# A change to a kernel

A Trainium2 kernel in raw Bass. Each change is traced through the code before it is run; then its result is given, and at the end why.

## The inputs

The reference program's inputs, by name, type and shape:

~~~text
x: float32 [2, 1024, 256]
cond_8: float32 [2, 8]
L0_cond_W_base: float32 [256, 256]
L0_cond_b_base: float32 [256]
L0_cond_As: float32 [8, 16, 256]
L0_cond_Bs: float32 [8, 256, 16]
L1_cond_weight: float32 [8, 256, 256]
L1_cond_mask: float32 [256, 256]
L1_cond_bias: float32 [256]
L2_cond_skill_gate: float32 [8, 256, 1024]
L2_cond_skill_up: float32 [8, 256, 1024]
L2_cond_skill_down: float32 [8, 1024, 256]
L2_cond_shared_gate: float32 [256, 1024]
L2_cond_shared_up: float32 [256, 1024]
L2_cond_shared_down: float32 [1024, 256]
L3_cond_W_up: float32 [8, 512, 256]
L3_cond_b_up: float32 [8, 512]
L3_cond_W_gate: float32 [8, 512, 256]
L3_cond_b_gate: float32 [8, 512]
L3_cond_W_down: float32 [8, 256, 512]
L3_cond_b_down: float32 [8, 256]
~~~

## The kernel

This version passes the check below. Parts that the changes do not touch are left out, as marked.

~~~python
from contextlib import ExitStack
import concourse.bass as bass
from concourse import mybir
F32 = mybir.dt.float32
F32R = mybir.dt.float32r
U32 = mybir.dt.uint32
ALU = mybir.AluOpType
ACT = mybir.ActivationFunctionType
P = 128
MOVE = 512
LORA_SCALING = 32.0 / 16.0
MOE_SCALE = 1.0 / 12.0
def cond_residual_stack(nc, x, cond, w_base, b_base, lora_a, lora_b, l1_w, l1_mask, l1_bias,
                        moe_gate, moe_up, moe_down, sh_gate, sh_up, sh_down,
                        w_up, b_up, w_gate, b_gate, w_down, b_down, out):
    B, T, D = x.shape
    G = cond.shape[1]
    R = lora_a.shape[1]
    KD = D // P
    TB = T // P
    CH = T // MOVE
    TC = MOVE // P
# ... lines 23 to 26 left out
    PASSES = 3
    L3U = w_up.shape[1] // P
    G2U = PASSES * UPP
    UNIT0 = [0, G2U, 2 * G2U, 2 * G2U + L3U, 2 * G2U + 2 * L3U]
    END = [CH * u for u in UNIT0[1:]]
    assert (KD, CH, B, L3U, QPP, G * R) == (2, 2, 2, UPQ, 2, P)
    SLOT = 3 * 16
    x_t = x.rearrange("b (t p) d -> p b t d", p=P)
    out_t = out.rearrange("b (t p) d -> p b t d", p=P)
    with ExitStack() as ctx:
        def sb(name, shape, dt=F32):
            return ctx.enter_context(nc.sbuf_tensor(name, shape, dt))
        def sem(name):
            return ctx.enter_context(nc.semaphore(name))
        x_f = sb("x_f", [P, KD, B * T])
        x_hi = sb("x_hi", [P, KD, B * T], F32R)
        x_lo = sb("x_lo", [P, KD, B * T], F32R)
        x_nat = sb("x_nat", [P, B, TB, D])
        g_f = sb("g_f", [P, 2, MOVE])
# ... lines 46 to 49 left out
        raw_dn = sb("raw_dn", [P, QPP, UPQ, D])
        gu_hi = sb("gu_hi", [P, 2, 2 * KD, P], F32R)
        gu_lo = sb("gu_lo", [P, 2, 2 * KD, P], F32R)
        dn_hi = sb("dn_hi", [P, 2, D], F32R)
# ... lines 54 to 62 stand in the diff
        as_nat = sb("as_nat", [P, D])
        as_w = sb("as_w", [P, B, D])
        wb = sb("wb", [P, KD, D])
        mask_nat = sb("mask_nat", [P, KD, D])
        mask_t = sb("mask_t", [P, KD, D])
        w0i = sb("w0i", [P, KD, B, D])
        w1it = sb("w1it", [P, KD, B, D])
        m_hi = sb("m_hi", [P, B, KD, D], F32R)
        m_lo = sb("m_lo", [P, B, KD, D], F32R)
        b0_col = sb("b0_col", [P, KD])
        b1_col = sb("b1_col", [P, KD])
# ... lines 74 to 79 stand in the diff
        top_e = sb("top_e", [P, B, 8])
        r_sum = sb("r_sum", [P, B])
        r_inv = sb("r_inv", [P, B])
# ... lines 83 to 85 left out
        w_pass = sb("w_pass", [P, B, PASSES])
# ... lines 87 to 89 left out
        banks = [ctx.enter_context(nc.psum_tensor(f"bank{n}", [P, MOVE], F32)) for n in range(8)]
        acc = banks[0:4]
        act_ps, lin_ps = banks[4], banks[5]
# ... lines 93 to 109 stand in the diff
            sem(n) for n in ("r_max", "r_idx", "r_neg", "r_exp", "r_inv_ok", "r_p", "r_s2", "r_w"))
        guhi_ok, gulo_ok, dnhi_ok, dnlo_ok = (sem(n) for n in ("guhi_ok", "gulo_ok", "dnhi_ok", "dnlo_ok"))
        act_mm, lin_mm, g_ok, h_ok, hhi_ok, hlo_ok, down_mm = (
            sem(n) for n in ("act_mm", "lin_mm", "g_ok", "h_ok", "hhi_ok", "hlo_ok", "down_mm"))
        acc_out = sem("acc_out")
        x3_hi, x3_lo = sem("x3_hi"), sem("x3_lo")
        l3_tp, l3_ok = sem("l3_tp"), sem("l3_ok")
        out_tp = [sem(f"out_tp{n}") for n in range(2)]
        out_ok = [sem(f"out_ok{n}") for n in range(2)]
        stored = sem("stored")
# ... lines 120 to 127 stand in the diff
        def _(sp):
            for n in range(G // 2):
                sp.dma_start(l1_nat[:, 2 * n:2 * n + 2, :, :].rearrange("p g k d -> p (g k) d"),
                             l1_w[2 * n:2 * n + 2, :, :].rearrange("g (k p) d -> p (g k) d", p=P)
                             ).then_inc(s_l1[n], 16)
            def load_quad(slot, gate, up, down):
                cols = slice(slot * QW, (slot + 1) * QW)
                for a, w in ((0, gate), (1, up)):
                    sp.dma_start(raw_gu[:, slot, a, :, :],
# ... lines 137 to 145 stand in the diff
                    sp.dma_start(l3_ug[:, b, a, :, :],
                                 w[bass.ds(e, 1), :, :].rearrange("o (j p) d -> p (o j) d", p=P)
                                 ).then_inc(s_l3[b], 16)
                sp.dma_start(l3_dn[:, b, :, :],
                             w_down[bass.ds(e, 1), :, :].rearrange("o (m p) h -> p (o m) h", p=P)
                             ).then_inc(s_l3[b], 16)
                with nc.allow_non_contiguous_dma(reason="bias columns"):
                    for col, v in ((bu_col, b_up), (bg_col, b_gate), (bd_col, b_down)):
# ... lines 154 to 159 stand in the diff
            def freed(q):
                sp.wait_ge(gulo_ok, (q - QPP + 1) * UPQ)
                sp.wait_ge(dnlo_ok, (q - QPP + 1) * UPQ)
# ... lines 163 to 179 left out
            for b in range(B):
                for c in range(CH):
                    for n in range(2):
                        sp.wait_ge(out_ok[n], b * CH + c + 1)
                        t0 = c * TC + 2 * n
                        sp.dma_start(out_t[:, b, t0:t0 + 2, :], x_nat[:, b, t0:t0 + 2, :]).then_inc(stored, 16)
            sp.wait_ge(stored, 16 * B * CH * 2)
        @block.gpsimd
        def _(pool):
            nc.gpsimd.memset(ident[:, :], 0.0).then_inc(zeroed, 1)
# ... lines 190 to 195 stand in the diff
                                        ALU.subtract).then_inc(gulo_ok, 1)
                pool.wait_ge(dnhi_ok, v + 1)
                nc.gpsimd.tensor_tensor(dn_lo[:, slot, :], dn_src, dn_hi[:, slot, :].bitcast(F32),
                                        ALU.subtract).then_inc(dnlo_ok, 1)
            def x3_low(b):
                for c in range(CH):
                    for m in range(KD):
                        pool.wait_ge(x3_hi, (b * CH + c) * KD + m + 1)
# ... lines 204 to 220 left out
                             l3_w[:, b, j, 2 * KD * P:])
                    if b == 0 and j == 2:
                        x3_low(1)
# ... lines 224 to 258 stand in the diff
                    act.wait_ge(lin_mm, CH * v - CH)
                nc.scalar.activation(gu_hi[:, slot, :, :], src, ACT.Copy).then_inc(guhi_ok, 1)
            def split_dn(v, slot, src, loaded, count):
# ... lines 262 to 264 left out
                nc.scalar.activation(dn_hi[:, slot, :], src, ACT.Copy).then_inc(dnhi_ok, 1)
# ... lines 266 to 272 left out
            def l3_gu(b, j):
                split_gu(UNIT0[2 + b] + j, j % 2,
                         l3_w[:, b, j, 0:2 * KD * P].rearrange("p (a c) -> p a c", c=P),
# ... lines 276 to 294 stand in the diff
                act.wait_ge(h_ok, s + 1)
                if not isinstance(s, int) or s >= 2:
                    act.wait_ge(down_mm, s - 1)
                nc.scalar.activation(h_hi[:, c, :], h_f[:, c, :], ACT.Copy).then_inc(hhi_ok, 1)
            def l3_evac(b, j):
                half = 3 * P
                for n in range(2):
                    act.wait_ge(l3_tp, 2 * (b * L3U + j) + n + 1)
                    nc.scalar.activation(l3_w[:, b, j, n * half:(n + 1) * half], tp_ps[n][:, 0:half], ACT.Copy
                                         ).then_inc(l3_ok, 1)
            def x3_high(b, c):
                for m in range(KD):
# ... lines 307 to 317 stand in the diff
                                x3_high(begins, s - 1)
                        if c == 0:
                            if j + 1 < UPP:
                                l2_dn(p, j + 1)
                            elif last:
                                l3_dn(0, 0)
                            else:
                                l2_dn(p + 1, 0)
                        elif j + 2 < UPP:
                            l2_gu(p, j + 2)
                        elif last:
# ... lines 329 to 344 stand in the diff
                    for c in range(CH):
                        s = j * CH + c
                        step(CH * UNIT0[2 + b] + s, c, ACT.Silu, bu_col[:, b, j:j + 1])
                        if b == 0 and s < L3U:
# ... lines 349 to 351 left out
                        if b == 1 and 1 <= s <= CH:
                            out_copy(0, s - 1)
# ... lines 354 to 447 stand in the diff
                    mm.then_inc(made, 1)
            def down(s, u, slot, c, start, stop):
                pe.wait_ge(dnlo_ok, u + 1)
                pe.wait_ge(hhi_ok, s + 1)
                for m in range(KD):
                    for w in (dn_lo, dn_hi):
                        nc.tensor.matmul(acc[2 * m + c][:, :], w[:, slot, m * P:(m + 1) * P], h_hi[:, c, :],
                                         start=start and w is dn_lo, stop=False, skip_group_check=True)
                pe.wait_ge(hlo_ok, s + 1)
                for m in range(KD):
# ... lines 458 to 481 stand in the diff
                             (group is not None and group > 0 and i == 0) or (last and i == 2 * CH - 1))
                    if hook:
                        hook(i)
            def l3_transposes(b, j):
                if j == 0:
                    pe.wait_ge(s_l3[b], 48)
                blocks = [l3_ug[:, b, a, j, k * P:(k + 1) * P] for a in range(2) for k in range(KD)]
                blocks += [l3_dn[:, b, m, j * P:(j + 1) * P] for m in range(KD)]
                for n in range(2):
                    if b or j:
                        pe.wait_ge(l3_ok, 2 * (b * L3U + j) + n - 1)
                    for i in range(3):
                        mm = nc.tensor.transpose(tp_ps[n][:, i * P:(i + 1) * P], blocks[3 * n + i], ident[:, :])
                    mm.then_inc(l3_tp, 1)
            def out_transposes(b, c):
                pe.wait_ge(acc_out, KD * (CH * (B + b) + c + 1))
                for n in range(2):
                    if b * CH + c:
                        pe.wait_ge(out_ok[n], b * CH + c)
                    else:
                        pe.wait_ge(l3_ok, 2 * B * L3U)
                    for i in range(2):
                        t0 = b * T + (c * TC + 2 * n + i) * P
                        for m in range(KD):
                            mm = nc.tensor.transpose(tp_ps[n][:, i * D + m * P:i * D + (m + 1) * P],
                                                     x_f[:, m, t0:t0 + P], ident[:, :])
# ... lines 508 to 514 stand in the diff
                u0 = UNIT0[B + b]
                two_units(u0, b, group=B + b,
# ... lines 517 to 559 stand in the diff
            for b in range(B):
                nc.vector.tensor_scalar(top_p[:, b, :], top_e[:, b, 0:2], r_inv[:, b:b + 1], None, ALU.mult
                                        ).then_inc(r_p, 1)
            dve.wait_ge(r_p, B)
            nc.vector.tensor_tensor(r_sum[:, :], top_p[:, :, 0], top_p[:, :, 1], ALU.add).then_inc(r_s2, 1)
# ... lines 565 to 567 left out
            nc.vector.memset(w_pass[:, :, 0:1], 1.0).then_inc(r_w, 1)
            for b in range(B):
                nc.vector.tensor_scalar(w_raw[:, b, :], top_p[:, b, :], r_inv[:, b:b + 1], None, ALU.mult
                                        ).then_inc(r_w, 1)
            dve.wait_ge(r_w, 1 + B)
            nc.vector.tensor_scalar(w_part[:, :, :], w_raw[:, :, :], 1.0 - MOE_SCALE, None, ALU.mult).then_inc(r_w, 1)
# ... lines 574 to 613 stand in the diff
                if layer == 2:
                    nc.vector.scalar_tensor_tensor(out=h_f[:, c, :], in0=g_f[:, c, :], scalar=w, in1=lin_ps[:, :],
                                                   op0=ALU.mult, op1=ALU.mult).then_inc(h_ok, 1)
                else:
                    nc.vector.scalar_tensor_tensor(out=h_f[:, c, :], in0=lin_ps[:, :], scalar=w, in1=g_f[:, c, :],
                                                   op0=ALU.add, op1=ALU.mult).then_inc(h_ok, 1)
                dve.wait_ge(hhi_ok, s + 1)
                nc.vector.tensor_tensor(h_lo[:, c, :], h_f[:, c, :], h_hi[:, c, :].bitcast(F32), ALU.subtract
                                        ).then_inc(hlo_ok, 1)
            def take(group, b, c):
                dve.wait_ge(down_mm, END[group] - 1 + c)
                for m in range(KD):
# ... lines 626 to 628 left out
                    else:
                        nc.vector.scalar_tensor_tensor(out=x_f[:, m, tokens(b, c)], in0=acc[2 * m + c][:, :],
                                                       scalar=bd_col[:, b, m:m + 1], in1=x_f[:, m, tokens(b, c)],
                                                       op0=ALU.add, op1=ALU.add).then_inc(acc_out, 1)
            def out_copy(b, c):
                dve.wait_ge(out_tp[1], b * CH + c + 1)
                nc.vector.tensor_copy(x_nat[:, b, c * TC + 2:c * TC + 4, :].rearrange("p t d -> p (t d)"),
                                      tp_ps[1][:, :]).then_inc(out_ok[1], 1)
            def l2_units(b, p, first):
                with dve.Fori(first, UPP) as j:
# ... lines 639 to 645 stand in the diff
                step(END[0] + c, c, 2, w_pass[:, 1, 0:1])
            l2_units(1, 0, 1)
            with dve.Fori(1, PASSES) as p:
                l2_units(1, p, 0)
            for b in range(B):
                dve.wait_ge(s_bias[b], 48)
                for j in range(L3U):
                    for c in range(CH):
                        if j == 0:
                            take(1 + b, 1 - b, c)
                        step(CH * UNIT0[2 + b] + j * CH + c, c, 3, bg_col[:, b, j:j + 1])
                        if b == 1 and 1 <= j * CH + c <= CH:
# ... lines 658 to 665 stand in the diff
        'L3_cond_W_gate', 'L3_cond_b_gate', 'L3_cond_W_down', 'L3_cond_b_down']
def kernel(**inputs):
# ... lines 668 to 682 left out
~~~

## The check

Each version is built for the chip and then run in the instruction-level simulator with its race detector on. The run must end, and the outputs must be finite and agree with the reference within bounds. A version can fail by a data race, a semaphore race, a deadlock, NaN or inf, wrong values, a read of memory that it has not written, or a refusal by the build. The simulator fills memory that was never written with NaN and refuses most reads of bytes that still belong to an earlier tile.

## Change 1, to the kernel above

~~~diff
--- before.py
+++ after.py
@@ -54,9 +54,10 @@
         dn_lo = sb("dn_lo", [P, 2, D], F32R)
         l3_w = sb("l3_w", [P, B, L3U, 2 * KD * P + D])
         l1_nat = sb("l1_nat", [P, G, KD, D])
-        diag = sb("diag", [P, G, B, P])
+        diag = sb("diag", [P, G, P])
+        w1_nat = sb("w1_nat", [P, KD, D])
         l3_ug = l1_nat[:, :, :, :].rearrange("p (b a h) k d -> p b a (h k) d", b=B, a=2)
-        l3_dn = diag[:, :, :, :].rearrange("p (b m h) c q -> p b m (h c q)", b=B, m=KD)
+        l3_dn = sb("l3_dn", [P, B, KD, L3U * P])
         ident = sb("ident", [P, P])
         bs_nat = sb("bs_nat", [P, KD, G, R])
         bs_t = sb("bs_t", [P, D])
@@ -74,6 +75,7 @@
         b_eff = sb("b_eff", [P, B, KD])
         cond_r = sb("cond_r", [P, B, G])
         cond_er = sb("cond_er", [P, B])
+        lora_s = sb("lora_s", [P, B])
         top_v = sb("top_v", [P, B, 8])
         top_i = sb("top_i", [P, B, 8], U32)
         neg_m = sb("neg_m", [P, B])
@@ -93,17 +95,18 @@
         tp_ps = banks[6:8]
         s_cond, s_er, s_bs, s_as, s_wb, s_mask, s_b0, s_b1 = (
             sem(n) for n in ("cond_in", "er_in", "bs_in", "as_in", "wb_in", "mask_in", "b0_in", "b1_in"))
-        s_x = [sem(f"x_in{b}") for b in range(B)]
+        s_x = [[sem(f"x_in{b}{c}") for c in range(CH)] for b in range(B)]
         s_l1 = [sem(f"l1_in{n}") for n in range(G // 2)]
         s_raw = [sem(f"raw_in{n}") for n in range(QPP)]
         s_l3 = [sem(f"l3_in{b}") for b in range(B)]
         s_bias = [sem(f"l3_bias_in{b}") for b in range(B)]
-        zeroed, ident_ok, diag_ok, wbi_ok, asw_ok = (
-            sem(n) for n in ("zeroed", "ident_ok", "diag_ok", "wbi_ok", "asw_ok"))
+        zeroed, ident_ok, diag_ok, wbi_ok, loras_ok, asw_ok = (
+            sem(n) for n in ("zeroed", "ident_ok", "diag_ok", "wbi_ok", "loras_ok", "asw_ok"))
+        w1n_sum, w1n_masked, w1n_ok, w1t_tp = (sem(n) for n in ("w1n_sum", "w1n_masked", "w1n_ok", "w1t_tp"))
         bst_tp, bst_ok, maskt_tp, maskt_ok = (sem(n) for n in ("bst_tp", "bst_ok", "maskt_tp", "maskt_ok"))
         xt_tp, xt_hi, xt_lo = (sem(n) for n in ("xt_tp", "xt_hi", "xt_lo"))
-        w0_mm, w0_ok, w1_mm, w1_masked, w1_ok = (
-            sem(n) for n in ("w0_mm", "w0_ok", "w1_mm", "w1_masked", "w1_ok"))
+        w0_mm, w0_ok, w1_mm, w1_masked, w1_ok, w1b_ok, warm = (
+            sem(n) for n in ("w0_mm", "w0_ok", "w1_mm", "w1_masked", "w1_ok", "w1b_ok", "warm"))
         m_mm, mhi_ok, mlo_ok, be_mm, be_ok = (sem(n) for n in ("m_mm", "mhi_ok", "mlo_ok", "be_mm", "be_ok"))
         x2_mm, x2_f, x2_hi, x2_lo = (sem(n) for n in ("x2_mm", "x2_f", "x2_hi", "x2_lo"))
         r_max, r_idx, r_neg, r_exp, r_inv_ok, r_p, r_s2, r_w = (
@@ -120,8 +123,13 @@
         block = ctx.enter_context(nc.Block())
         def tokens(b, c):
             return slice(b * T + c * MOVE, b * T + (c + 1) * MOVE)
-        def x2_bank(b, c, m):
-            return banks[4 + 2 * c + m] if b == 0 else banks[2 * c + m]
+        def xt_bank(b, c, k):
+            return banks[2 * k + c] if b == 0 else tp_ps[k]
+        x2_bank = xt_bank
+        def m_bank(b):
+            return banks[5] if b == 0 else tp_ps[0]
+        def be_bank(b):
+            return banks[4] if b == 0 else tp_ps[1]
         def l2_unit(j):
             return j // UPQ, j % UPQ
         @block.sync
@@ -137,9 +145,14 @@
                                  w[:, cols].rearrange("(k p) c -> p k c", p=P)).then_inc(s_raw[slot], 16)
                 sp.dma_start(raw_dn[:, slot, :, :],
                              down[cols, :].rearrange("(j p) d -> p j d", p=P)).then_inc(s_raw[slot], 16)
+            def load_x(b):
+                for c in range(CH):
+                    sp.dma_start(x_nat[:, b, c * TC:(c + 1) * TC, :], x_t[:, b, c * TC:(c + 1) * TC, :]
+                                 ).then_inc(s_x[b][c], 16)
+            load_x(0)
             for slot in range(QPP):
                 load_quad(slot, sh_gate, sh_up, sh_down)
-            sp.dma_start(x_nat[:, 1, :, :], x_t[:, 1, :, :]).then_inc(s_x[1], 16)
+            load_x(1)
             def load_l3(b):
                 e = sp.value_load(top_i[0:1, b, 0:1], min_val=0, max_val=G - 1)
                 for a, w in ((0, w_up), (1, w_gate)):
@@ -154,6 +167,7 @@
                         sp.dma_start(col[:, b, :], v[bass.ds(e, 1), :].rearrange("o (j p) -> p (o j)", p=P)
                                      ).then_inc(s_bias[b], 16)
             sp.wait_ge(r_idx, B)
+            sp.wait_ge(w1n_sum, G)
             sp.wait_ge(w1_mm, KD)
             for b in range(B):
                 load_l3(b)
@@ -190,6 +204,11 @@
             pool.wait_ge(zeroed, 1)
             nc.gpsimd.affine_select(out=ident[:, :], in_=ident[:, :], compare_op=ALU.not_equal, fill=1.0,
                                     base=0, pattern=[[-1, P]], channel_multiplier=1).then_inc(ident_ok, 1)
+            pool.wait_ge(ident_ok, 1)
+            pool.wait_ge(s_cond, 16)
+            for g in range(G):
+                nc.gpsimd.tensor_scalar(diag[:, g, :], ident[:, :], cond_r[:, 1, g:g + 1], None, ALU.mult
+                                        ).then_inc(diag_ok, 1)
             def split_lo(v, slot, gu_src, dn_src):
                 pool.wait_ge(guhi_ok, v + 1)
                 nc.gpsimd.tensor_tensor(gu_lo[:, slot, :, :], gu_src, gu_hi[:, slot, :, :].bitcast(F32),
@@ -224,35 +243,55 @@
         @block.scalar
         def _(act):
             act.dma_start(cond_r[:, :, :], bass.AP(cond.tensor, 0, [[0, P], [G, B], [1, G]])).then_inc(s_cond, 16)
-            act.dma_start(mask_nat[:, :, :], l1_mask.rearrange("(k p) d -> p k d", p=P)).then_inc(s_mask, 16)
-            for k in range(KD):
-                act.dma_start(bs_nat[:, k, :, :], lora_b[:, k * P:(k + 1) * P, :].rearrange("e p r -> p e r")
-                              ).then_inc(s_bs, 16)
-            act.dma_start(as_nat[:, :], lora_a.rearrange("e r c -> (e r) c")).then_inc(s_as, 16)
             with nc.allow_non_contiguous_dma(reason="columns"):
                 for b in range(B):
                     act.dma_start(cond_er[:, b:b + 1], bass.AP(cond.tensor, b * G, [[1, G], [0, R], [1, 1]])
                                   ).then_inc(s_er, 16)
+            act.dma_start(as_nat[:, :], lora_a.rearrange("e r c -> (e r) c")).then_inc(s_as, 16)
+            for k in range(KD):
+                act.dma_start(bs_nat[:, k, :, :], lora_b[:, k * P:(k + 1) * P, :].rearrange("e p r -> p e r")
+                              ).then_inc(s_bs, 16)
+            act.dma_start(mask_nat[:, :, :], l1_mask.rearrange("(k p) d -> p k d", p=P)).then_inc(s_mask, 16)
+            act.dma_start(wb[:, :, :], w_base.rearrange("(k p) d -> p k d", p=P)).then_inc(s_wb, 16)
+            with nc.allow_non_contiguous_dma(reason="columns"):
                 act.dma_start(b0_col[:, :], b_base.rearrange("(k p) -> p k", p=P)).then_inc(s_b0, 16)
                 act.dma_start(b1_col[:, :], l1_bias.rearrange("(k p) -> p k", p=P)).then_inc(s_b1, 16)
-            act.dma_start(wb[:, :, :], w_base.rearrange("(k p) d -> p k d", p=P)).then_inc(s_wb, 16)
-            act.dma_start(x_nat[:, 0, :, :], x_t[:, 0, :, :]).then_inc(s_x[0], 16)
+            act.wait_ge(s_er, 32)
+            nc.scalar.activation(lora_s[:, :], cond_er[:, :], ACT.Copy, scale=LORA_SCALING).then_inc(loras_ok, 1)
+            act.wait_ge(loras_ok, 1)
+            act.wait_ge(s_as, 16)
+            for b in range(B):
+                nc.scalar.activation(as_w[:, b, :], as_nat[:, :], ACT.Copy, scale=lora_s[:, b:b + 1]
+                                     ).then_inc(asw_ok, 1)
+            act.wait_ge(bst_tp, 1)
+            nc.scalar.activation(bs_t[:, :], banks[5][:, 0:D], ACT.Copy).then_inc(bst_ok, 1)
+            act.wait_ge(maskt_tp, 1)
+            nc.scalar.activation(mask_t[:, :, :].rearrange("p k d -> p (k d)"), banks[4][:, :], ACT.Copy
+                                 ).then_inc(maskt_ok, 1)
             for b in range(B):
                 act.wait_ge(r_neg, b + 1)
                 nc.scalar.activation(top_e[:, b, :], top_v[:, b, :], ACT.Exp, bias=neg_m[:, b:b + 1],
                                      accum_out=r_sum[:, b:b + 1]).then_inc(r_exp, 1)
-            act.wait_ge(bst_tp, 1)
-            nc.scalar.activation(bs_t[:, :], tp_ps[0][:, 0:D], ACT.Copy).then_inc(bst_ok, 1)
-            act.wait_ge(maskt_tp, 1)
-            nc.scalar.activation(mask_t[:, :, :].rearrange("p k d -> p (k d)"), tp_ps[1][:, :], ACT.Copy
-                                 ).then_inc(maskt_ok, 1)
-            def xt_high(b):
-                for n in range(4):
-                    act.wait_ge(xt_tp, 4 * b + n + 1)
-                    nc.scalar.activation(x_hi[:, n // 2, tokens(b, n % 2)], banks[n][:, :], ACT.Copy
+            nc.scalar.activation(g_f[:, 0, 0:8], top_v[:, 0, :], ACT.Gelu_apprx_tanh).then_inc(warm, 1)
+            def xt_high(b, c):
+                for k in range(KD):
+                    act.wait_ge(xt_tp, (b * CH + c) * KD + k + 1)
+                    nc.scalar.activation(x_hi[:, k, tokens(b, c)], xt_bank(b, c, k)[:, :], ACT.Copy
                                          ).then_inc(xt_hi, 1)
-            xt_high(0)
-            xt_high(1)
+            def m_high(b):
+                act.wait_ge(m_mm, b + 1)
+                nc.scalar.activation(m_hi[:, b, :, :], m_bank(b)[:, :].rearrange("p (k d) -> p k d", k=KD),
+                                     ACT.Copy).then_inc(mhi_ok, 1)
+            def x2_high(b, c):
+                for m in range(KD):
+                    act.wait_ge(x2_f, (b * CH + c) * KD + m + 1)
+                    nc.scalar.activation(x_hi[:, m, tokens(b, c)], x_f[:, m, tokens(b, c)], ACT.Copy
+                                         ).then_inc(x2_hi, 1)
+            xt_high(0, 0)
+            act.wait_ge(w1t_tp, 1)
+            nc.scalar.activation(w1it[:, :, 0, :], banks[4][:, :].rearrange("p (k d) -> p k d", k=KD), ACT.Copy
+                                 ).then_inc(w1_ok, 1)
+            xt_high(0, 1)
             def split_gu(v, slot, src, loaded, count):
                 act.wait_ge(loaded, count)
                 if not isinstance(v, int) or v >= 2:
@@ -276,19 +315,14 @@
                          l3_ok, 2 * (b * L3U + j) + 2)
             def l3_dn(b, j):
                 split_dn(UNIT0[2 + b] + j, j % 2, l3_w[:, b, j, 2 * KD * P:], l3_ok, 2 * (b * L3U + j) + 2)
+            m_high(0)
             l2_gu(0, 0)
             l2_dn(0, 0)
+            x2_high(0, 0)
             l2_gu(0, 1)
-            for b in range(B):
-                act.wait_ge(m_mm, b + 1)
-                nc.scalar.activation(m_hi[:, b, :, :], banks[4 + b][:, :].rearrange("p (k d) -> p k d", k=KD),
-                                     ACT.Copy).then_inc(mhi_ok, 1)
-            for b in range(B):
-                for c in range(CH):
-                    for m in range(KD):
-                        act.wait_ge(x2_f, (b * CH + c) * KD + m + 1)
-                        nc.scalar.activation(x_hi[:, m, tokens(b, c)], x_f[:, m, tokens(b, c)], ACT.Copy
-                                             ).then_inc(x2_hi, 1)
+            x2_high(0, 1)
+            start = [lambda: m_high(1), lambda: xt_high(1, 0), lambda: xt_high(1, 1),
+                     lambda: x2_high(1, 0), lambda: x2_high(1, 1)]
             def step(s, c, func, bias):
                 act.wait_ge(act_mm, s + 1)
                 nc.scalar.activation(g_f[:, c, :], act_ps[:, :], func, bias=bias).then_inc(g_ok, 1)
@@ -307,11 +341,13 @@
                     act.wait_ge(acc_out, (b * CH + c) * KD + m + 1)
                     nc.scalar.activation(x_hi[:, m, tokens(b, c)], x_f[:, m, tokens(b, c)], ACT.Copy
                                          ).then_inc(x3_hi, 1)
-            def l2_pass(p, begins=None, last=False):
+            def l2_pass(p, begins=None, last=False, between=()):
                 for j in range(UPP):
                     for c in range(CH):
                         step(p * UPP * CH + j * CH + c, c, ACT.Gelu_apprx_tanh, 0.0)
                         s = j * CH + c
+                        if s < len(between):
+                            between[s]()
                         if begins is not None and s < L3U:
                             l3_evac(begins, s)
                             if 1 <= s <= CH:
@@ -329,16 +365,17 @@
                             l3_gu(0, j + 2 - UPP)
                         else:
                             l2_gu(p + 1, j + 2 - UPP)
-            l2_pass(0)
+            l2_pass(0, between=start)
             with act.Fori(1, PASSES) as p:
                 l2_pass(p)
             l2_pass(PASSES, begins=0)
             for p in range(PASSES + 1, 2 * PASSES):
                 l2_pass(p, last=p == 2 * PASSES - 1)
-            def out_copy(b, c):
-                act.wait_ge(out_tp[0], b * CH + c + 1)
-                nc.scalar.activation(x_nat[:, b, c * TC:c * TC + 2, :].rearrange("p t d -> p (t d)"),
-                                     tp_ps[0][:, :], ACT.Copy).then_inc(out_ok[0], 1)
+            def out_copy(b, c, n=0):
+                act.wait_ge(out_tp[n], b * CH + c + 1)
+                t0 = c * TC + 2 * n
+                nc.scalar.activation(x_nat[:, b, t0:t0 + 2, :].rearrange("p t d -> p (t d)"),
+                                     tp_ps[n][:, :], ACT.Copy).then_inc(out_ok[n], 1)
             for b in range(B):
                 act.wait_ge(s_bias[b], 48)
                 for j in range(L3U):
@@ -354,94 +391,119 @@
                         nb, nj = (b, j + 1 + c) if j + 1 + c < L3U else (b + 1, j + 1 + c - L3U)
                         if nb < B:
                             (l3_gu if c else l3_dn)(nb, nj)
-            for c in range(CH):
-                out_copy(1, c)
+            out_copy(1, 0)
+            out_copy(1, 0, n=1)
+            out_copy(1, 1)
         @block.tensor
         def _(pe):
             pe.wait_ge(ident_ok, 1)
+            pe.wait_ge(s_bs, 32)
+            for k in range(KD):
+                mm = nc.tensor.transpose(banks[5][:, k * P:(k + 1) * P],
+                                         bs_nat[:, k, :, :].rearrange("p e r -> p (e r)"), ident[:, :])
+            mm.then_inc(bst_tp, 1)
             pe.wait_ge(s_mask, 16)
             for k in range(KD):
                 for o in range(KD):
-                    mm = nc.tensor.transpose(tp_ps[1][:, k * D + o * P:k * D + (o + 1) * P],
+                    mm = nc.tensor.transpose(banks[4][:, k * D + o * P:k * D + (o + 1) * P],
                                              mask_nat[:, o, k * P:(k + 1) * P], ident[:, :])
             mm.then_inc(maskt_tp, 1)
-            pe.wait_ge(s_bs, 32)
-            for k in range(KD):
-                mm = nc.tensor.transpose(tp_ps[0][:, k * P:(k + 1) * P],
-                                         bs_nat[:, k, :, :].rearrange("p e r -> p (e r)"), ident[:, :])
-            mm.then_inc(bst_tp, 1)
+            def w1_sum(g):
+                pe.wait_ge(s_l1[g // 2], 16)
+                pe.wait_ge(diag_ok, g + 1)
+                for k in range(KD):
+                    for o in range(KD):
+                        mm = nc.tensor.matmul(tp_ps[k][:, o * P:(o + 1) * P], l1_nat[:, g, o, k * P:(k + 1) * P],
+                                              diag[:, g, :], start=(g == 0 and o == 0), stop=(g == G - 1),
+                                              skip_group_check=True)
+                    if g == G - 1:
+                        mm.then_inc(w1_mm, 1)
+            for g in range(4):
+                w1_sum(g)
             pe.wait_ge(bst_ok, 1)
             pe.wait_ge(asw_ok, B)
             for k in range(KD):
-                nc.tensor.matmul(banks[4 + k][:, :], bs_t[:, k * P:(k + 1) * P],
+                nc.tensor.matmul(banks[2 * k + 1][:, :], bs_t[:, k * P:(k + 1) * P],
                                  as_w[:, :, :].rearrange("p b c -> p (b c)"), start=True, stop=True
                                  ).then_inc(w0_mm, 1)
-            def xt(b):
-                pe.wait_ge(s_x[b], 16)
-                for n in range(4):
-                    if b:
-                        pe.wait_ge(xt_lo, n + 1)
-                    k, c = n // 2, n % 2
+            for g in range(4, G):
+                w1_sum(g)
+            def xt(b, c):
+                pe.wait_ge(s_x[b][c], 16)
+                for k in range(KD):
                     for t in range(TC):
-                        mm = nc.tensor.transpose(banks[n][:, t * P:(t + 1) * P],
+                        mm = nc.tensor.transpose(xt_bank(b, c, k)[:, t * P:(t + 1) * P],
                                                  x_nat[:, b, c * TC + t, k * P:(k + 1) * P], ident[:, :])
                     mm.then_inc(xt_tp, 1)
-            pe.wait_ge(maskt_ok, 1)
-            pe.wait_ge(diag_ok, B)
-            for g in range(G):
-                if g % 2 == 0:
-                    pe.wait_ge(s_l1[g // 2], 16)
-                for k in range(KD):
-                    for o in range(KD):
-                        mm = nc.tensor.matmul(
-                            tp_ps[k][:, :].rearrange("p (b d) -> p b d", b=B)[:, :, o * P:(o + 1) * P],
-                            l1_nat[:, g, o, k * P:(k + 1) * P], diag[:, g, :, :],
-                            start=(g == 0 and o == 0), stop=(g == G - 1), skip_group_check=True)
-                    if g == G - 1:
-                        mm.then_inc(w1_mm, 1)
-                if g == 3:
-                    xt(0)
-            pe.wait_ge(w0_ok, KD * B)
-            for b in range(B):
-                if b == 0:
-                    pe.wait_ge(w1_ok, KD * B)
+            def m_product(b):
                 for cb in range(KD):
                     for k in range(KD):
-                        mm = nc.tensor.matmul(banks[4 + b][:, cb * D:(cb + 1) * D],
+                        mm = nc.tensor.matmul(m_bank(b)[:, cb * D:(cb + 1) * D],
                                               w0i[:, k, b, cb * P:(cb + 1) * P], w1it[:, k, b, :],
                                               start=(k == 0), stop=(k == KD - 1), skip_group_check=True)
                 mm.then_inc(m_mm, 1)
-            pe.wait_ge(s_b0, 16)
-            for b in range(B):
                 for m in range(KD):
                     for k in range(KD):
-                        mm = nc.tensor.matmul(banks[6][:, b * KD + m:b * KD + m + 1],
+                        mm = nc.tensor.matmul(be_bank(b)[:, m:m + 1],
                                               w1it[:, k, b, m * P:(m + 1) * P], b0_col[:, k:k + 1],
                                               start=(k == 0), stop=(k == KD - 1), skip_group_check=True)
-            mm.then_inc(be_mm, 1)
-            xt(1)
-            for b in range(B):
-                pe.wait_ge(xt_lo, 4 * b + 4)
-                pe.wait_ge(mlo_ok, B)
-                for c in range(CH):
-                    if b == 0 and c == 1:
-                        pe.wait_ge(be_ok, 1)
-                    for m in range(KD):
-                        n = 0
+                mm.then_inc(be_mm, 1)
+            def x2(b, c):
+                pe.wait_ge(xt_lo, (b * CH + c + 1) * KD)
+                pe.wait_ge(mhi_ok, b + 1)
+                for m in range(KD):
+                    n = 0
+                    for w, y in ((m_hi, x_hi), (m_lo, x_hi), (m_hi, x_lo)):
+                        if m == 0 and w is m_lo:
+                            pe.wait_ge(mlo_ok, b + 1)
                         for k in range(KD):
-                            for w, y in ((m_lo, x_hi), (m_hi, x_hi), (m_hi, x_lo)):
-                                mm = nc.tensor.matmul(x2_bank(b, c, m)[:, :], w[:, b, k, m * P:(m + 1) * P],
-                                                      y[:, k, tokens(b, c)], start=(n == 0),
-                                                      stop=(n == 3 * KD - 1))
-                                n += 1
-                        mm.then_inc(x2_mm, 1)
-            def gate_up(s, slot, b, c):
+                            mm = nc.tensor.matmul(x2_bank(b, c, m)[:, :], w[:, b, k, m * P:(m + 1) * P],
+                                                  y[:, k, tokens(b, c)], start=(n == 0),
+                                                  stop=(n == 3 * KD - 1))
+                            n += 1
+                    mm.then_inc(x2_mm, 1)
+            xt(0, 0)
+            pe.wait_ge(w1n_ok, KD)
+            pe.wait_ge(maskt_ok, 1)
+            for k in range(KD):
+                for o in range(KD):
+                    mm = nc.tensor.transpose(banks[4][:, k * D + o * P:k * D + (o + 1) * P],
+                                             w1_nat[:, o, k * P:(k + 1) * P], ident[:, :])
+            mm.then_inc(w1t_tp, 1)
+            pe.wait_ge(w0_ok, KD * B)
+            xt(0, 1)
+            pe.wait_ge(s_b0, 16)
+            pe.wait_ge(w1_ok, 1)
+            m_product(0)
+            for c in range(CH):
+                x2(0, c)
+            def start_before(i):
+                if i == 0:
+                    pe.wait_ge(w1b_ok, KD)
+                    m_product(1)
+                elif i <= CH:
+                    pe.wait_ge(mlo_ok, B)
+                    pe.wait_ge(be_ok, B)
+                    pe.wait_ge(xt_lo, (CH + i - 1) * KD)
+                    xt(1, i - 1)
+                else:
+                    pe.wait_ge(xt_lo, 2 * CH * KD)
+                    x2(1, 0)
+            def start_after(i):
+                if i == CH + 1:
+                    pe.wait_ge(x2_f, (CH + 1) * KD)
+                    x2(1, 1)
+            def gate_up(s, slot, b, c, weights_lo=None, tokens_lo=None):
                 for a, bank, free, made in ((0, act_ps, g_ok, act_mm), (1, lin_ps, h_ok, lin_mm)):
                     if not isinstance(s, int) or s >= 1:
                         pe.wait_ge(free, s)
                     n = 0
-                    for k in range(KD):
-                        for w, y in ((gu_lo, x_hi), (gu_hi, x_hi), (gu_hi, x_lo)):
+                    for w, y in ((gu_hi, x_hi), (gu_lo, x_hi), (gu_hi, x_lo)):
+                        if a == 0 and w is gu_lo and weights_lo is not None:
+                            pe.wait_ge(gulo_ok, weights_lo)
+                        if a == 0 and y is x_lo and tokens_lo is not None:
+                            pe.wait_ge(*tokens_lo)
+                        for k in range(KD):
                             mm = nc.tensor.matmul(bank[:, :], w[:, slot, a * KD + k, :], y[:, k, tokens(b, c)],
                                                   start=(n == 0), stop=(n == 3 * KD - 1))
                             n += 1
@@ -458,24 +520,25 @@
                     mm = nc.tensor.matmul(acc[2 * m + c][:, :], dn_hi[:, slot, m * P:(m + 1) * P], h_lo[:, c, :],
                                           start=False, stop=stop, skip_group_check=True)
                 mm.then_inc(down_mm, 1)
-            def two_units(u, b, group=None, last=False, hook=None):
+            def two_units(u, b, group=None, last=False, hook=None, before=None):
                 for i in range(2 * CH):
                     s = u * CH + i
+                    weights_lo = tokens_lo = None
                     if i % CH == 0:
-                        pe.wait_ge(gulo_ok, u + i // CH + 1)
+                        pe.wait_ge(guhi_ok, u + i // CH + 1)
+                        weights_lo = u + i // CH + 1
                     if group is not None and i < CH:
-                        if group == 0:
-                            pe.wait_ge(x2_lo, KD * (i + 1))
-                        elif group == 1:
-                            pe.wait_ge(x2_lo, KD * (CH + i + 1))
-                        else:
-                            pe.wait_ge(x3_lo, KD * (CH * b + i + 1))
-                    gate_up(s, i // CH, b, i % CH)
+                        hi_ok, lo_ok = (x2_hi, x2_lo) if group < B else (x3_hi, x3_lo)
+                        pe.wait_ge(hi_ok, KD * (CH * b + i + 1))
+                        tokens_lo = lo_ok, KD * (CH * b + i + 1)
+                    gate_up(s, i // CH, b, i % CH, weights_lo, tokens_lo)
+                    if before:
+                        before(i)
                     if not (group == 0 and i == 0):
                         if group is not None and group > 0 and 1 <= i <= CH:
                             pe.wait_ge(acc_out, KD * (CH * (group - 1) + i))
                         if group == 0 and i == 1:
-                            pe.wait_ge(x2_f, KD * CH * B)
+                            pe.wait_ge(x2_f, KD * CH)
                         down_slot = ((i - 1) // CH) % 2
                         down(s - 1, u + (i - 1) // CH, down_slot, (i - 1) % CH,
                              group is not None and 1 <= i <= CH,
@@ -508,7 +571,8 @@
                     mm.then_inc(out_tp[n], 1)
             for b in range(B):
                 u0 = UNIT0[b]
-                two_units(u0, b, group=b, hook=(lambda i: l3_transposes(0, i)) if b else None)
+                two_units(u0, b, group=b, before=None if b else start_before,
+                          hook=(lambda i: l3_transposes(0, i)) if b else start_after)
                 with pe.Fori(u0 + 2, u0 + G2U, 2) as u:
                     two_units(u, b)
             for b in range(B):
@@ -517,43 +581,84 @@
                           hook=(lambda i: l3_transposes(1, i)) if b == 0 else
                           (lambda i: out_transposes(0, i - 1) if 1 <= i <= CH else None))
                 two_units(u0 + 2, b, last=True)
+            down(END[3] - 1, UNIT0[4] - 1, 1, CH - 1, False, True)
             out_transposes(1, 0)
-            down(END[3] - 1, UNIT0[4] - 1, 1, CH - 1, False, True)
             out_transposes(1, 1)
         @block.vector
         def _(dve):
-            dve.wait_ge(ident_ok, 1)
             dve.wait_ge(s_cond, 16)
             for b in range(B):
-                for g in range(G):
-                    ins = nc.vector.tensor_scalar(diag[:, g, b, :], ident[:, :], cond_r[:, b, g:g + 1], None, ALU.mult)
-                ins.then_inc(diag_ok, 1)
-            for b in range(B):
                 nc.vector.max(top_v[:, b, :], cond_r[:, b, :]).then_inc(r_max, 1)
+            for b in range(B):
                 dve.wait_ge(r_max, b + 1)
                 nc.vector.max_index(top_i[:, b, :], top_v[:, b, :], cond_r[:, b, :]).then_inc(r_idx, 1)
                 nc.vector.tensor_scalar(neg_m[:, b:b + 1], top_v[:, b, 0:1], -1.0, None, ALU.mult).then_inc(r_neg, 1)
-            dve.wait_ge(s_as, 16)
-            dve.wait_ge(s_er, 32)
-            for b in range(B):
-                nc.vector.tensor_scalar(as_w[:, b, :], as_nat[:, :], cond_er[:, b:b + 1], LORA_SCALING,
-                                        ALU.mult, ALU.mult).then_inc(asw_ok, 1)
+            for g in range(G):
+                dve.wait_ge(s_l1[g // 2], 16)
+                if g == 0:
+                    nc.vector.tensor_scalar(w1_nat[:, :, :], l1_nat[:, 0, :, :], cond_r[:, 0, 0:1], None, ALU.mult
+                                            ).then_inc(w1n_sum, 1)
+                else:
+                    dve.wait_ge(w1n_sum, g)
+                    nc.vector.scalar_tensor_tensor(out=w1_nat[:, :, :], in0=l1_nat[:, g, :, :],
+                                                   scalar=cond_r[:, 0, g:g + 1], in1=w1_nat[:, :, :],
+                                                   op0=ALU.mult, op1=ALU.add).then_inc(w1n_sum, 1)
+            dve.wait_ge(s_mask, 16)
+            dve.wait_ge(w1n_sum, G)
+            nc.vector.tensor_tensor(w1_nat[:, :, :], w1_nat[:, :, :], mask_nat[:, :, :], ALU.mult
+                                    ).then_inc(w1n_masked, 1)
             dve.wait_ge(s_wb, 16)
+            dve.wait_ge(ident_ok, 1)
             for k in range(KD):
                 nc.vector.tensor_tensor(wb[:, k, k * P:(k + 1) * P], wb[:, k, k * P:(k + 1) * P], ident[:, :],
                                         ALU.add).then_inc(wbi_ok, 1)
+            dve.wait_ge(w1n_masked, 1)
+            for k in range(KD):
+                nc.vector.tensor_tensor(w1_nat[:, k, k * P:(k + 1) * P], w1_nat[:, k, k * P:(k + 1) * P],
+                                        ident[:, :], ALU.add).then_inc(w1n_ok, 1)
             dve.wait_ge(wbi_ok, KD)
             for k in range(KD):
                 dve.wait_ge(w0_mm, k + 1)
                 for b in range(B):
-                    nc.vector.tensor_tensor(w0i[:, k, b, :], banks[4 + k][:, b * D:(b + 1) * D], wb[:, k, :],
+                    nc.vector.tensor_tensor(w0i[:, k, b, :], banks[2 * k + 1][:, b * D:(b + 1) * D], wb[:, k, :],
                                             ALU.add).then_inc(w0_ok, 1)
-            def xt_low(b):
-                for n in range(4):
-                    dve.wait_ge(xt_hi, 4 * b + n + 1)
-                    nc.vector.tensor_tensor(x_lo[:, n // 2, tokens(b, n % 2)], banks[n][:, :],
-                                            x_hi[:, n // 2, tokens(b, n % 2)].bitcast(F32),
-                                            ALU.subtract).then_inc(xt_lo, 1)
+            def xt_low(b, c):
+                for k in range(KD):
+                    dve.wait_ge(xt_hi, (b * CH + c) * KD + k + 1)
+                    nc.vector.tensor_tensor(x_lo[:, k, tokens(b, c)], xt_bank(b, c, k)[:, :],
+                                            x_hi[:, k, tokens(b, c)].bitcast(F32), ALU.subtract).then_inc(xt_lo, 1)
+            def m_low(b):
+                dve.wait_ge(mhi_ok, b + 1)
+                nc.vector.tensor_tensor(m_lo[:, b, :, :].rearrange("p k d -> p (k d)"), m_bank(b)[:, :],
+                                        m_hi[:, b, :, :].rearrange("p k d -> p (k d)").bitcast(F32),
+                                        ALU.subtract).then_inc(mlo_ok, 1)
+                dve.wait_ge(be_mm, b + 1)
+                dve.wait_ge(s_b1, 16)
+                nc.vector.tensor_tensor(b_eff[:, b, :], be_bank(b)[:, 0:KD], b1_col[:, :], ALU.add).then_inc(be_ok, 1)
+            def x2_low(b, c):
+                dve.wait_ge(x2_mm, (b * CH + c + 1) * KD)
+                dve.wait_ge(be_ok, b + 1)
+                for m in range(KD):
+                    nc.vector.tensor_scalar(x_f[:, m, tokens(b, c)], x2_bank(b, c, m)[:, :],
+                                            b_eff[:, b, m:m + 1], None, ALU.add).then_inc(x2_f, 1)
+                for m in range(KD):
+                    dve.wait_ge(x2_hi, (b * CH + c) * KD + m + 1)
+                    nc.vector.tensor_tensor(x_lo[:, m, tokens(b, c)], x_f[:, m, tokens(b, c)],
+                                            x_hi[:, m, tokens(b, c)].bitcast(F32), ALU.subtract).then_inc(x2_lo, 1)
+            xt_low(0, 0)
+            xt_low(0, 1)
+            m_low(0)
+            dve.wait_ge(maskt_ok, 1)
+            for k in range(KD):
+                dve.wait_ge(w1_mm, k + 1)
+                nc.vector.tensor_tensor(w1it[:, k, 1, :], tp_ps[k][:, 0:D], mask_t[:, k, :], ALU.mult
+                                        ).then_inc(w1_masked, 1)
+            for k in range(KD):
+                dve.wait_ge(w1_masked, k + 1)
+                nc.vector.tensor_tensor(w1it[:, k, 1, k * P:(k + 1) * P], w1it[:, k, 1, k * P:(k + 1) * P],
+                                        ident[:, :], ALU.add).then_inc(w1b_ok, 1)
+            x2_low(0, 0)
+            x2_low(0, 1)
             dve.wait_ge(r_exp, B)
             nc.vector.reciprocal(r_inv[:, :], r_sum[:, :]).then_inc(r_inv_ok, 1)
             dve.wait_ge(r_inv_ok, 1)
@@ -574,40 +679,6 @@
             dve.wait_ge(r_w, 2 + B)
             nc.vector.scalar_tensor_tensor(out=w_pass[:, :, 1:PASSES], in0=w_raw[:, :, :], scalar=MOE_SCALE,
                                            in1=w_part[:, :, :], op0=ALU.mult, op1=ALU.add).then_inc(r_w, 1)
-            xt_low(0)
-            for k in range(KD):
-                dve.wait_ge(w1_mm, k + 1)
-                for b in range(B):
-                    nc.vector.tensor_tensor(w1it[:, k, b, :], tp_ps[k][:, b * D:(b + 1) * D], mask_t[:, k, :],
-                                            ALU.mult).then_inc(w1_masked, 1)
-            for k in range(KD):
-                for b in range(B):
-                    dve.wait_ge(w1_masked, k * B + b + 1)
-                    nc.vector.tensor_tensor(w1it[:, k, b, k * P:(k + 1) * P], w1it[:, k, b, k * P:(k + 1) * P],
-                                            ident[:, :], ALU.add).then_inc(w1_ok, 1)
-            for b in range(B):
-                dve.wait_ge(mhi_ok, b + 1)
-                nc.vector.tensor_tensor(m_lo[:, b, :, :].rearrange("p k d -> p (k d)"), banks[4 + b][:, :],
-                                        m_hi[:, b, :, :].rearrange("p k d -> p (k d)").bitcast(F32),
-                                        ALU.subtract).then_inc(mlo_ok, 1)
-            dve.wait_ge(be_mm, 1)
-            dve.wait_ge(s_b1, 16)
-            for b in range(B):
-                ins = nc.vector.tensor_tensor(b_eff[:, b, :], banks[6][:, b * KD:(b + 1) * KD], b1_col[:, :], ALU.add)
-            ins.then_inc(be_ok, 1)
-            xt_low(1)
-            dve.wait_ge(be_ok, 1)
-            for b in range(B):
-                for c in range(CH):
-                    dve.wait_ge(x2_mm, (b * CH + c + 1) * KD)
-                    for m in range(KD):
-                        nc.vector.tensor_scalar(x_f[:, m, tokens(b, c)], x2_bank(b, c, m)[:, :],
-                                                b_eff[:, b, m:m + 1], None, ALU.add).then_inc(x2_f, 1)
-                    for m in range(KD):
-                        dve.wait_ge(x2_hi, (b * CH + c) * KD + m + 1)
-                        nc.vector.tensor_tensor(x_lo[:, m, tokens(b, c)], x_f[:, m, tokens(b, c)],
-                                                x_hi[:, m, tokens(b, c)].bitcast(F32),
-                                                ALU.subtract).then_inc(x2_lo, 1)
             def step(s, c, layer, w):
                 dve.wait_ge(lin_mm, s + 1)
                 dve.wait_ge(g_ok, s + 1)
@@ -639,7 +710,14 @@
                     for c in range(CH):
                         step((b * PASSES + p) * UPP * CH + j * CH + c, c, 2, w_pass[:, b, bass.ds(p, 1)])
             dve.wait_ge(r_w, 3 + B)
-            with dve.Fori(0, PASSES) as p:
+            start = [lambda: m_low(1), lambda: xt_low(1, 0), lambda: xt_low(1, 1),
+                     lambda: x2_low(1, 0), lambda: x2_low(1, 1)]
+            for s in range(3 * CH):
+                step(s, s % CH, 2, w_pass[:, 0, 0:1])
+                if s < len(start):
+                    start[s]()
+            l2_units(0, 0, 3)
+            with dve.Fori(1, PASSES) as p:
                 l2_units(0, p, 0)
             for c in range(CH):
                 take(0, 0, c)
@@ -658,8 +736,7 @@
                             out_copy(0, j * CH + c - 1)
             for c in range(CH):
                 take(3, 1, c)
-            for c in range(CH):
-                out_copy(1, c)
+            out_copy(1, 1)
 _INS = ['x', 'cond_8', 'L0_cond_W_base', 'L0_cond_b_base', 'L0_cond_As', 'L0_cond_Bs', 'L1_cond_weight',
         'L1_cond_mask', 'L1_cond_bias', 'L2_cond_skill_gate', 'L2_cond_skill_up', 'L2_cond_skill_down',
         'L2_cond_shared_gate', 'L2_cond_shared_up', 'L2_cond_shared_down', 'L3_cond_W_up', 'L3_cond_b_up',
~~~

### Trace

1. Hunks in order.
- Buffers: `diag` becomes [P,G,P]; `w1_nat`, `lora_s` and a separate `l3_dn` appear.
- Semaphores: `s_x` is split per (b,c); `loras_ok`, `w1n_*`, `w1t_tp`, `w1b_ok` and `warm` are new.
- Banks: `xt_bank` is `banks[2k+c]` for b=0 and `tp_ps[k]` for b=1, and `x2_bank` is the same. M uses bank 5 or 6, b_eff bank 4 or 7.
- SP: x loads move and split; a `w1n_sum` wait precedes the expert loads.
- Pool: builds eight diagonals from `cond_r[:, 1, g]`.
- ACT: DMA order changes, `as_w` moves here, a warm-up Gelu is added, batch 1's start is interleaved through `between`, and `out_copy` takes n.
- PE: the start is rewritten, the matmul order changes, hi and lo waits are split, and the last down moves.
- DVE: sums batch 0's `w1_nat`; batch 1's start is interleaved with six static steps; one output copy is dropped.

2. Space. The `l3_dn` view of the old diag implies h=2 and 512 = L3U*P, so L3U=4. Growth is 4096 + 2048 + 8192 - 8192 + 8 = 6152 bytes per partition. With T=1024 and D=256 the four x buffers take 65536, and the printed raw, split, L3 and setup buffers add roughly 120 KiB. Lines 46 to 49 are left out; if they hold the three h buffers and raw_gu, the total is near 203 KB against the about 208 KiB that remain after the scratch. The exact total cannot be formed from print, but that leaves more than 5 KiB.

3. Aliasing. `l3_ug` still overlays `l1_nat`, which DVE now reads as well. SP waits for `w1n_sum` at G, meaning all eight DVE sums, and for `w1_mm` at KD, which is PE's final matmul. Both readers are finished before the expert loads. `l3_dn` no longer overlays anything.

4. Batch 0's W1. For g=0 DVE writes `w1_nat`; g=1..7 each wait `w1n_sum >= g` before re-reading it. The mask waits for G, and the identity waits for `w1n_masked`. These semaphores supply the same-engine read-after-write order that the Trainium skill's Vector engine page says the drain does not give. PE waits `w1n_ok` 2, then transposes into bank 4 with block k at columns k*D and block o inside it. ACT copies this as (k d) into `w1it[:, :, 0, :]`: the layout agrees, and `w1_ok` 1 is the one increment.

5. Batch 1's W1. Pool waits `ident_ok` and `s_cond`, and PE waits `diag_ok >= g+1`. Only g=0,o=0 has start. Does o=1 at g=0 accumulate stale data? Start clears the whole bank's bits, so its columns are overwritten, and later g add. DVE waits `w1_mm`, multiplies by `mask_t` (after `maskt_ok`), then adds identity after `w1_masked`. `w1b_ok` is 2 before PE's `m_product(1)` overwrites tp_ps.

6. Early banks. Bank 5 holds the lora transpose until ACT's `bst_ok`, waited before the W0 matmuls and so before M. Bank 4 holds the mask until `maskt_ok`, then the W1 transpose until `w1_ok`, then b_eff. Banks 1 and 3 hold W0 until `w0_ok` 4, then `xt(0, 1)`. Banks 0 and 2 take `xt(0, 0)`, and `x2(0, 0)` waits `xt_lo` 2, which itself follows `xt_hi`. Each owner ends before the next begins.

7. Does gate_up at s=0, with no `free` wait, overwrite bank 4 while b_eff is being read? PE first waits `x2_hi` 2; that follows `x2_f`, and DVE's `x2_low` waits `be_ok` 1. For bank 5, `x2` has waited `mlo_ok` 1, which follows `mhi_ok` 1. Down at i=1 waits `x2_f` 4, freeing all four acc banks.

8. Interleaving on tp_ps, by trip.
- i=0: gate_up(0), then `m_product(1)`. ACT step 0 then `m_high(1)`; DVE step 0 then `m_low(1)`.
- i=1: PE waits `mlo_ok` 2, `be_ok` 2 and `xt_lo` 4, then `xt(1, 0)`, then down(0). ACT and DVE finish step 1, then split it.
- i=2: `xt_lo` 6 frees both banks for `xt(1, 1)`; down(1) follows.
- i=3: `xt_lo` 8, then `x2(1, 0)`, bringing `x2_mm` to 6; down(2). DVE's `x2_low(1, 0)` waits exactly 6. The hook waits `x2_f` 6 and issues `x2(1, 1)`.
- Step 4: DVE waits `x2_mm` 8 and ACT follows `x2_f`.
ACT step 3 needs `down_mm` 2, supplied at i=2. Step 4's gate_up comes from PE's Fori after the hook. No cycle appears. DVE's six static steps cover j=0..2, and `l2_units(0, 0, 3)` continues at s=6; UPP's line is left out.

9. The first `l3_transposes(0, 0)` writes tp_ps without a wait on `l3_ok`. Is `x2(1, 1)` read by then? `x2_hi` 6 alone would not show it. But PE has passed gate_up steps needing `h_ok` far above 6, and DVE's step 5 comes after `x2_low(1, 1)` in its strict FIFO queue. The read has therefore completed.

10. x_hi and x_lo overwrites: `x2_low` waits for both m products of its chunk before issuing `x2_f`, so PE has finished reading that chunk. Splitting hi and lo waits is sound: gu_hi and x_hi are guarded by `guhi_ok` and `x2_hi`/`x3_hi`, while gu_lo and x_lo are guarded inside a=0 before their first use, and a=1 comes later. Pool's gu_lo(1) precedes its wait for dnhi 2, so `gulo_ok` 2 does not hang on a later ACT step.

11. The unwaited `warm`: it writes `g_f[:, 0, 0:8]` and step 0 overwrites it, both on ACT. Step 0 waits `act_mm` 1, which descends from `x2_hi`, an ACT increment issued after the warm-up on a FIFO engine. Ordered. Its input `top_v` is covered by `r_neg`. ACT's pointer `scale=lora_s` is legal by the ScalarE page of the Trainium skill; `loras_ok` and `s_as` guard it, and `s_er` 32 is the full count of two DMAs.

12. Ending. Down(END[3]-1) writes acc banks 1 and 3, while `take(3, 1, 0)` reads 0 and 2. `out_ok[1]` now has two incrementing engines: DVE makes 1 and 2, ACT makes 3, DVE makes 4. ACT's waits `out_tp[1]` 3, which PE produces only after `out_ok[1]` 2; DVE's last waits `out_tp[1]` 4, produced after 3. No two increments compete. DVE takes both chunks before its last copy, and the moved down feeds the second of them, so nothing waits in a circle.

13. Remaining: `x_nat` chunks wait their own `s_x[b][c]`; the router moves after `x2_low(0, 1)` yet `r_w` 3+B still precedes step 0. Nothing found fails. The riskiest access is `x2(1, 1)` into tp_ps, closed by `pe.wait_ge(x2_f, (CH + 1) * KD)`; the dual-engine `out_ok[1]` comes next, closed by PE's wait on it. The forecast is a pass, with residual doubt in the left-out lines.

Verdict before the run: it passes the check (chance of passing: 85 in 100).

### Result

The version passed the check.

## Why change 1 passed

A near version failed with a data race:

~~~text
PsumBankConflict: PSUM bank conflict (core 0): PE WRITE(bank0) and the earlier DVE READ(bank0) both use PSUM bank 0, partitions 0-31, and nothing orders them: the earlier instruction is DVE instruction #24 and engine PE is only synchronized with DVE instructions through #23.
Prior Instruction I-2623 : DVE TensorTensor wait:S[xt_hi]>=1 out=[dt.float32r@x_lo_set:[[4096, 128], [1, 512]]] in=[dt.float32@bank0_set:[[512, 128], [1, 512]], dt.float32@x_hi_set:[[4096, 128], [1, 512]]] op=AluOpType.subtract  update:S[xt_lo]++1
[cut]
~~~

From that version to this one:

~~~diff
--- before.py
+++ after.py
@@ -450,10 +450,11 @@
                 mm.then_inc(be_mm, 1)
             def x2(b, c):
+                pe.wait_ge(xt_lo, (b * CH + c + 1) * KD)
+                pe.wait_ge(mhi_ok, b + 1)
                 for m in range(KD):
                     n = 0
                     for w, y in ((m_hi, x_hi), (m_lo, x_hi), (m_hi, x_lo)):
-                        if m == 0:
-                            pe.wait_ge(mhi_ok if w is m_hi else mlo_ok, b + 1)
-                            pe.wait_ge(xt_hi if y is x_hi else xt_lo, (b * CH + c + 1) * KD)
+                        if m == 0 and w is m_lo:
+                            pe.wait_ge(mlo_ok, b + 1)
                         for k in range(KD):
                             mm = nc.tensor.matmul(x2_bank(b, c, m)[:, :], w[:, b, k, m * P:(m + 1) * P],
~~~

The easiest place to break was the reuse of one bank by `xt` and `x2`: `x2_bank = xt_bank`, so for `x2(0, 0)` the first output is bank 0, which ACT and DVE still read to form `x_hi` and `x_lo`. In this version `pe.wait_ge(xt_lo, (b * CH + c + 1) * KD)` stands before the first matmul. DVE's `xt_low` increments `xt_lo` after reading the bank, and it waits `xt_hi`, so ACT's read of that bank is finished too.

The near version waited for `xt_lo` only when `y` became `x_lo`, the third pair of the loop. Its first matmul, `m_hi` with `x_hi`, needed only `mhi_ok` and `xt_hi`. The message shows the result: PE WRITE(bank0) against a DVE TensorTensor that reads bank0, writes `x_lo` and updates `xt_lo`, PE being synchronized with DVE "through #23" while the reader is #24. The wait guarded the operand but came too late for the output bank.

The rule comes from the message, and the Trainium skill's PSUM page agrees: two engines on one bank and quadrant must be ordered. `mlo_ok` may stay late: batch 0's M is in bank 5, which `x2(0, c)` does not write, and for batch 1 `start_before` already waits `mlo_ok` at B before `xt(1, 0)` and `x2(1, 0)` write `tp_ps[0]`.

On a chip. No chip run of this version is shown, and a pass in the simulator leaves that open.

The trace in hindsight. The forecast was right. Step 6 decided it: `x2(0, 0)` waits `xt_lo` 2, which follows `xt_hi`, so both readers of banks 0 and 2 are finished.

Step 7 holds: recounted, no number there is wrong. Step 2's "roughly 120 KiB" is too high for the printed buffers, which come to about 106 KiB by their shapes. Its conclusion that space remains is not affected.

Step 13 ranked `x2(1, 1)` riskiest; the near run points to `x2(0, 0)` on bank 0. Step 2's total rested on left-out lines; the pass settles that the build finds space. Step 8 left UPP unseen.

To carry over. When a matmul's output bank is the same bank its operands were copied from, check that the wait for the last reader of the bank stands before the first matmul that writes it, not merely before the first use of the operand that reader produces.
